# A change to a kernel

A Trainium2 kernel in Tile for eight cores. Each change is traced through the code before it is run; then its result is given, and at the end why.

## The reference

~~~python
import numpy as np
import jax
import jax.numpy as jnp
def _softmax(x, axis=-1):
    return jax.nn.softmax(x, axis=axis)
def _gelu(x):
    return jax.nn.gelu(x, approximate=True)
def _silu(x):
    return jax.nn.silu(x)
def _sigmoid(x):
    return jax.nn.sigmoid(x)
def _layernorm(x, axis=-1, eps=1e-05):
    m = jnp.mean(x, axis=axis, keepdims=True)
    v = jnp.var(x, axis=axis, keepdims=True)
    return (x - m) / jnp.sqrt(v + eps)
def _scatter_add(tgt, idx, src, axis=0):
    return tgt.at[idx].add(src)
def _segment_sum(src, seg, n):
    return jax.ops.segment_sum(src, seg, n)
kernel_name = 'mk_prb_d1_jaxref_r4_77c99b'
def setup_float32(seed: int=0):
    np.random.seed(seed)
    _w = jnp.asarray
    def _L0_attn_setup():
        import jax, jax.numpy as jnp
        import numpy as np
        B, N, D = (2, 512, 256)
        H, WS = (16, 128)
        DH = D // H
        HALF = WS // 2
        key = jax.random.key(0)
        ks = jax.random.split(key, 5)
        return {'x': jax.random.normal(ks[0], (B, N, D), dtype=jnp.float32), 'Wqkv': jax.random.normal(ks[1], (D, 3 * D), dtype=jnp.float32) * 0.02, 'bqkv': jax.random.normal(ks[2], (3 * D,), dtype=jnp.float32) * 0.02, 'Wout': jax.random.normal(ks[3], (D, D), dtype=jnp.float32) * 0.02, 'bout': jax.random.normal(ks[4], (D,), dtype=jnp.float32) * 0.02}
    _L0_attn_in = _L0_attn_setup()
    def _L0_ffn_setup():
        import jax, jax.numpy as jnp
        import numpy as np
        NEG_INF = -1e+30
        def _moe_forward(x, router_w, router_b, w1, b1, w2, b2, top_k=2):
            B, S, D = x.shape
            E = router_w.shape[1]
            logits = jnp.einsum('bsd,de->bse', x, router_w) + router_b
            top_vals, top_idx = jax.lax.top_k(logits, top_k)
            keep = jax.nn.one_hot(top_idx, E, dtype=logits.dtype).sum(-2) > 0
            sparse_logits = jnp.where(keep, logits, NEG_INF)
            gating = jax.nn.softmax(sparse_logits, axis=-1)
            xf = x.reshape(-1, D)
            gf = gating.reshape(-1, E)
            h = jax.nn.relu(jnp.einsum('td,edh->eth', xf, w1) + b1[:, None, :])
            y = jnp.einsum('eth,ehd->etd', h, w2) + b2[:, None, :]
            out = jnp.einsum('etd,te->td', y, gf)
            return out.reshape(B, S, D)
        key = jax.random.key(0)
        ks = jax.random.split(key, 5)
        B, S, D, E, H = (2, 512, 256, 8, 1024)
        scale = 0.02
        return {'x': jax.random.normal(ks[0], (B, S, D), dtype=jnp.float32), 'router_w': jax.random.normal(ks[1], (D, E), dtype=jnp.float32) * scale, 'router_b': jnp.zeros((E,), dtype=jnp.float32), 'w1': jax.random.normal(ks[2], (E, D, H), dtype=jnp.float32) * scale, 'b1': jnp.zeros((E, H), dtype=jnp.float32), 'w2': jax.random.normal(ks[3], (E, H, D), dtype=jnp.float32) * scale, 'b2': jnp.zeros((E, D), dtype=jnp.float32)}
    _L0_ffn_in = _L0_ffn_setup()
    _d = {'L0_attn_x': _L0_attn_in['x'], 'L0_attn_Wqkv': _L0_attn_in['Wqkv'], 'L0_attn_bqkv': _L0_attn_in['bqkv'], 'L0_attn_Wout': _L0_attn_in['Wout'], 'L0_attn_bout': _L0_attn_in['bout'], 'L0_ffn_router_w': _L0_ffn_in['router_w'], 'L0_ffn_router_b': _L0_ffn_in['router_b'], 'L0_ffn_w1': _L0_ffn_in['w1'], 'L0_ffn_b1': _L0_ffn_in['b1'], 'L0_ffn_w2': _L0_ffn_in['w2'], 'L0_ffn_b2': _L0_ffn_in['b2']}
    _x0 = _d['L0_attn_x']
    _d['L0_attn_x'] = jax.random.normal(jax.random.fold_in(jax.random.key(0), 1), (8, 512, 256), dtype=_x0.dtype)
    del _x0
    return _d
def reference_float32(L0_attn_x, L0_attn_Wqkv, L0_attn_bqkv, L0_attn_Wout, L0_attn_bout, L0_ffn_router_w, L0_ffn_router_b, L0_ffn_w1, L0_ffn_b1, L0_ffn_w2, L0_ffn_b2):
    def _L0_attn_ref(x, Wqkv, bqkv, Wout, bout):
        import jax, jax.numpy as jnp
        import numpy as np
        B, N, D = (2, 512, 256)
        H, WS = (16, 128)
        DH = D // H
        HALF = WS // 2
        b, n, d = x.shape
        scale = DH ** (-0.5)
        qkv = x @ Wqkv + bqkv
        q, k, v = jnp.split(qkv, 3, axis=-1)
        def heads(t):
            return t.reshape(b, n, H, DH).transpose(0, 2, 1, 3)
        q, k, v = (heads(q), heads(k), heads(v))
        scores = jnp.einsum('bhid,bhjd->bhij', q, k) * scale
        idx = jnp.arange(n)
        band = jnp.abs(idx[:, None] - idx[None, :]) <= HALF
        neg = jnp.asarray(jnp.finfo(scores.dtype).min, scores.dtype)
        scores = jnp.where(band[None, None], scores, neg)
        attn = jax.nn.softmax(scores, axis=-1)
        out = jnp.einsum('bhij,bhjd->bhid', attn, v)
        out = out.transpose(0, 2, 1, 3).reshape(b, n, d)
        return out @ Wout + bout
    def _L0_ffn_ref(x, router_w, router_b, w1, b1, w2, b2):
        import jax, jax.numpy as jnp
        import numpy as np
        NEG_INF = -1e+30
        def _moe_forward(x, router_w, router_b, w1, b1, w2, b2, top_k=2):
            B, S, D = x.shape
            E = router_w.shape[1]
            logits = jnp.einsum('bsd,de->bse', x, router_w) + router_b
            top_vals, top_idx = jax.lax.top_k(logits, top_k)
            keep = jax.nn.one_hot(top_idx, E, dtype=logits.dtype).sum(-2) > 0
            sparse_logits = jnp.where(keep, logits, NEG_INF)
            gating = jax.nn.softmax(sparse_logits, axis=-1)
            xf = x.reshape(-1, D)
            gf = gating.reshape(-1, E)
            h = jax.nn.relu(jnp.einsum('td,edh->eth', xf, w1) + b1[:, None, :])
            y = jnp.einsum('eth,ehd->etd', h, w2) + b2[:, None, :]
            out = jnp.einsum('etd,te->td', y, gf)
            return out.reshape(B, S, D)
        return _moe_forward(x, router_w, router_b, w1, b1, w2, b2, top_k=2)
    x = L0_attn_x
    xn = _layernorm(x, axis=-1)
    x = x + _L0_attn_ref(xn, L0_attn_Wqkv, L0_attn_bqkv, L0_attn_Wout, L0_attn_bout) + _L0_ffn_ref(xn, L0_ffn_router_w, L0_ffn_router_b, L0_ffn_w1, L0_ffn_b1, L0_ffn_w2, L0_ffn_b2)
    return x
_drawn_inputs = setup_float32
def setup_float32(seed=0):
    import zlib
    import numpy as np
    out = dict(_drawn_inputs(seed))
    spreads = {'L0_ffn_router_b': (0.0, 0.303), 'L0_ffn_b1': (0.0, 0.537), 'L0_ffn_b2': (0.0, 0.1)}
    factors = {'L0_attn_Wqkv': 6.085, 'L0_attn_bqkv': 7.665, 'L0_attn_Wout': 5.009, 'L0_attn_bout': 2.933}
    for name, (base, spread) in spreads.items():
        noise = np.random.default_rng([zlib.crc32(name.encode()), seed]).standard_normal(out[name].shape)
        drawn = base * np.exp(spread * noise) if base else spread * noise
        out[name] = jnp.asarray(drawn.astype(out[name].dtype))
    for name, factor in factors.items():
        out[name] = (out[name] * factor).astype(out[name].dtype)
    return out
def setup_inputs():
    return {k: jnp.asarray(v).astype(jnp.bfloat16) for k, v in setup_float32(0).items()}
def reference(**inputs):
    out = reference_float32(**{k: v.astype(jnp.float32) for k, v in inputs.items()})
    return jax.tree.map(lambda v: v.astype(jnp.bfloat16), out)
~~~

## The kernel

This version passes the check below.

~~~python
import numpy as np
import concourse.bass as bass
import concourse.tile as tile
from concourse import mybir
from concourse.libnrt import (
    PhysicalAddress,
    get_dma_mask_from_physical,
    logical_to_physical_core_id,
)
from concourse.kernels.custom_comms.operand import DstId, remote_transfer
F32 = mybir.dt.float32
BF = mybir.dt.bfloat16
U32 = mybir.dt.uint32
AF = mybir.ActivationFunctionType
OP = mybir.AluOpType
AX = mybir.AxisListType
NE = 8
def input_shard_spec():
    return {"L0_attn_x": (("core_a", "core_b", "hbm"), None, None)}
def kernel(tc, ins, outs):
    nc = tc.nc
    x = ins["L0_attn_x"]
    wqkv, bqkv = ins["L0_attn_Wqkv"], ins["L0_attn_bqkv"]
    wout, bout = ins["L0_attn_Wout"], ins["L0_attn_bout"]
    rw, rb = ins["L0_ffn_router_w"], ins["L0_ffn_router_b"]
    w1, b1, w2, b2 = ins["L0_ffn_w1"], ins["L0_ffn_b1"], ins["L0_ffn_w2"], ins["L0_ffn_b2"]
    out = outs[0]
    p = np.arange(128)
    c64 = np.arange(64)
    maskLR = np.stack([c64[None, :] >= (p % 64)[:, None], c64[None, :] <= (p % 64)[:, None]], 1)
    hm = np.stack([(p % 32) // 16 == 0, (p % 32) // 16 == 1], 1)
    ones32 = (np.arange(32)[None, :] // 16) == (p // 64)[:, None]
    ident = np.eye(128)
    cf = np.concatenate(
        [maskLR.reshape(128, 128), hm, ones32, ident, np.tile(np.arange(8), (128, 1))], 1
    ).astype(np.float32)
    NCF = cf.shape[1]
    cf_d = nc.inline_tensor(cf)
    with tc.sbuf_pool(name="sb", bufs=1) as sb, tc.psum_pool(name="ps", bufs=1) as psp, tc.sbuf_pool(
        name="wk", bufs=2
    ) as wk, tc.sbuf_pool(name="wt", bufs=3) as wt:
        xt = sb.tile([128, 4, 256], BF, name="xt")
        nc.sync.dma_start(out=xt[:], in_=x[0].rearrange("(t p) d -> p t d", p=128))
        cft = sb.tile([128, NCF], F32, name="cft")
        nc.scalar.dma_start(out=cft[:], in_=cf_d[:])
        wq_s = sb.tile([128, 2, 768], BF, name="wq_s")
        nc.scalar.dma_start(out=wq_s[:], in_=wqkv[:, :].rearrange("(k p) n -> p k n", p=128))
        rw_s = sb.tile([128, 2, 8], BF, name="rw_s")
        nc.sync.dma_start(out=rw_s[:], in_=rw[:, :].rearrange("(k p) n -> p k n", p=128))
        bqk_s = sb.tile([128, 4], BF, name="bqk_s")
        nc.sync.dma_start(out=bqk_s[:], in_=bqkv[0:512].rearrange("(k p) -> p k", p=128))
        bvb_s = sb.tile([128, 256], BF, name="bvb_s")
        nc.sync.dma_start(out=bvb_s[:], in_=bqkv[512:768].unsqueeze(0).broadcast_to([128, 256]))
        rbb_s = sb.tile([128, 8], BF, name="rbb_s")
        nc.sync.dma_start(out=rbb_s[:], in_=rb[:].unsqueeze(0).broadcast_to([128, 8]))
        wo_s = sb.tile([128, 2, 256], BF, name="wo_s")
        nc.sync.dma_start(out=wo_s[:], in_=wout[:, :].rearrange("(k p) n -> p k n", p=128))
        b29 = sb.tile([9, 256], BF, name="b29")
        nc.sync.dma_start(out=b29[0:8, :], in_=b2[:, :])
        nc.sync.dma_start(out=b29[8:9, :], in_=bout[:].unsqueeze(0))
        b1r = sb.tile([64, 128], BF, name="b1r")
        nc.sync.dma_start(out=b1r[:], in_=b1[:, :].rearrange("e (c p) -> (e c) p", p=128))
        identb = sb.tile([128, 128], BF, name="identb")
        mlr = sb.tile([128, 2, 64], BF, name="mlr")
        on32 = sb.tile([128, 32], BF, name="on32")
        nc.vector.tensor_copy(mlr[:].rearrange("p a b -> p (a b)"), cft[:, 0:128])
        hmf = cft[:, 128:130]
        nc.vector.tensor_copy(on32[:], cft[:, 130:162])
        nc.vector.tensor_copy(identb[:], cft[:, 162:290])
        iota8 = cft[:, 290:298]
        bqkf = sb.tile([128, 4], F32, name="bqkf")
        nc.vector.tensor_copy(bqkf[:], bqk_s[:])
        kbm = sb.tile([128, 2, 2], F32, name="kbm")
        for m in range(2):
            nc.vector.tensor_scalar(kbm[:, m, :], hmf, bqkf[:, 2 + m : 3 + m], None, OP.mult)
        xn = sb.tile([128, 4, 256], BF, name="xn")
        st = sb.tile([128, 4, 6], F32, name="st")
        mv = sb.tile([128, 4, 2], F32, name="mv")
        rstd = sb.tile([128, 4], F32, name="rstd")
        epst = sb.tile([128, 1], F32, name="epst")
        nc.vector.memset(epst[:], 1e-5)
        for t in range(4):
            nc.vector.bn_stats(st[:, t, :], xt[:, t, :])
            nc.vector.bn_aggr(mv[:, t, :], st[:, t, :])
        nc.scalar.activation(rstd[:], mv[:, :, 1], AF.Ln, bias=epst[:])
        nc.scalar.activation(rstd[:], rstd[:], AF.Exp, scale=-0.5)
        for t in range(4):
            nc.vector.tensor_scalar(xn[:, t, :], xt[:, t, :], mv[:, t, 0:1], rstd[:, t : t + 1], OP.subtract, OP.mult)
        xnT = sb.tile([128, 2, 512], BF, name="xnT")
        for k in range(2):
            pt = psp.tile([128, 512], BF, name="pt", tag="a", bufs=2)
            for t in range(4):
                nc.tensor.transpose(pt[:, t * 128 : (t + 1) * 128], xn[:, t, k * 128 : (k + 1) * 128], identb[:])
            nc.vector.tensor_copy(xnT[:, k, :], pt[:])
        pl = psp.tile([128, 4, 8], F32, name="pl", tag="a", bufs=2)
        for t in range(4):
            for k in range(2):
                nc.tensor.matmul(pl[:, t, :], xnT[:, k, t * 128 : (t + 1) * 128], rw_s[:, k, :], start=(k == 0), stop=(k == 1))
        lg = sb.tile([128, 4, 8], F32, name="lg")
        nc.vector.tensor_tensor(lg[:], pl[:], rbb_s[:].unsqueeze(1).broadcast_to([128, 4, 8]), OP.add)
        mx = sb.tile([128, 4, 8], F32, name="mx")
        mi = sb.tile([128, 4, 8], U32, name="mi")
        for t in range(4):
            nc.vector.max(mx[:, t, :], lg[:, t, :])
            nc.vector.max_index(mi[:, t, :], mx[:, t, :], lg[:, t, :])
        mif = sb.tile([128, 4, 2], F32, name="mif")
        nc.vector.tensor_copy(mif[:], mi[:, :, 0:2])
        gd = sb.tile([128, 4], F32, name="gd")
        nc.vector.tensor_tensor(gd[:], mx[:, :, 1], mx[:, :, 0], OP.subtract)
        gt = sb.tile([128, 4], F32, name="gt")
        nc.scalar.activation(gt[:], gd[:], AF.Exp)
        g1 = sb.tile([128, 4, 2], F32, name="g1")
        gs = sb.tile([128, 4], F32, name="gs")
        nc.vector.tensor_scalar(gs[:], gt[:], 1.0, None, OP.add)
        nc.vector.reciprocal(g1[:, :, 0], gs[:])
        nc.vector.tensor_tensor(g1[:, :, 1], gt[:], g1[:, :, 0], OP.mult)
        oh = sb.tile([128, 4, 2, 8], F32, name="oh")
        for k in range(2):
            nc.vector.tensor_tensor(
                oh[:, :, k, :],
                iota8.unsqueeze(1).broadcast_to([128, 4, 8]),
                mif[:, :, k].unsqueeze(2).broadcast_to([128, 4, 8]),
                OP.is_equal,
            )
        G = sb.tile([128, 4, 9], F32, name="G")
        tmpg = sb.tile([128, 4, 8], F32, name="tmpg")
        nc.vector.tensor_tensor(tmpg[:], oh[:, :, 0, :], g1[:, :, 0].unsqueeze(2).broadcast_to([128, 4, 8]), OP.mult)
        nc.vector.tensor_tensor(G[:, :, 0:8], oh[:, :, 1, :], g1[:, :, 1].unsqueeze(2).broadcast_to([128, 4, 8]), OP.mult)
        nc.vector.tensor_tensor(G[:, :, 0:8], G[:, :, 0:8], tmpg[:], OP.add)
        nc.vector.memset(G[:, :, 8:9], 1.0)
        Gb = sb.tile([128, 4, 9], BF, name="Gb")
        nc.vector.tensor_copy(Gb[:], G[:])
        pg = psp.tile([9, 512], BF, name="pg", tag="a", bufs=2)
        for t in range(4):
            nc.tensor.transpose(pg[:, t * 128 : (t + 1) * 128], Gb[:, t, :], identb[:])
        GT = sb.tile([9, 512], BF, name="GT")
        nc.vector.tensor_copy(GT[:], pg[:])
        pb1 = psp.tile([128, 64], BF, name="pb1", tag="a", bufs=2)
        nc.tensor.transpose(pb1[:], b1r[:], identb[0:64, 0:64])
        b1T = sb.tile([128, 64], F32, name="b1T")
        nc.vector.tensor_copy(b1T[:], pb1[:])
        qT = sb.tile([128, 2, 512], BF, name="qT")
        Kbd = sb.tile([128, 2, 8, 2, 64], BF, name="Kbd")
        for m in range(2):
            pq = psp.tile([128, 512], F32, name="pq", tag="a", bufs=2)
            for k in range(2):
                nc.tensor.matmul(pq[:], wq_s[:, k, m * 128 : (m + 1) * 128], xnT[:, k, :], start=(k == 0), stop=(k == 1))
            nc.scalar.activation(qT[:, m, :], pq[:], AF.Identity, bias=bqkf[:, m : m + 1])
            pk = psp.tile([128, 512], F32, name="pk", tag="a", bufs=2)
            for k in range(2):
                nc.tensor.matmul(pk[:], wq_s[:, k, 256 + m * 128 : 256 + (m + 1) * 128], xnT[:, k, :], start=(k == 0), stop=(k == 1))
            for e in range(2):
                nc.vector.tensor_scalar(
                    Kbd[:, m, :, e, :],
                    pk[:].rearrange("p (b c) -> p b c", b=8),
                    hmf[:, e : e + 1],
                    kbm[:, m, e : e + 1],
                    OP.mult,
                    OP.add,
                )
        Vbd = sb.tile([128, 8, 8, 32], BF, name="Vbd")
        nc.gpsimd.memset(Vbd[:], 0.0)
        xnTd = sb.tile([128, 2, 8, 2, 64], BF, name="xnTd")
        for e in range(2):
            nc.gpsimd.tensor_copy(xnTd[:, :, :, e, :], xnT[:].rearrange("p k (b c) -> p k b c", c=64))
        for bb in range(4):
            pv = psp.tile([128, 2, 256], F32, name="pv", tag="a", bufs=2)
            for j in range(2):
                for k in range(2):
                    nc.tensor.matmul(pv[:, j, :], xnTd[:, k, 2 * bb + j, :, :], wq_s[:, k, 512:768], start=(k == 0), stop=(k == 1))
            for e in range(2):
                for j in range(2):
                    ps_ = slice(64 * e, 64 * e + 64)
                    nc.vector.tensor_tensor(
                        Vbd[ps_, 2 * bb + j, :, 16 * e : 16 * e + 16],
                        pv[ps_, j, :].rearrange("p (r e d) -> p r e d", e=2, d=16)[:, :, e, :],
                        bvb_s[ps_, :].rearrange("p (r e d) -> p r e d", e=2, d=16)[:, :, e, :],
                        OP.add,
                    )
        P = sb.tile([128, 2, 8, 4, 192], BF, name="P")
        nc.gpsimd.memset(P[:, :, 0, :, 0:64], 0.0)
        nc.gpsimd.memset(P[:, :, 7, :, 128:192], 0.0)
        aT = sb.tile([128, 2, 512], BF, name="aT")
        def win(kb):
            lo = 64 if kb == 0 else 0
            hi = 128 if kb == 7 else 192
            return lo, hi
        for m in range(2):
            num = psp.tile([128, 512], F32, name="num", tag="num")
            den = psp.tile([128, 512], F32, name="den", tag="den")
            for kc in range(4):
                for rr in range(2):
                    s_ = psp.tile([128, 2, 512], F32, name="s_", tag="s", bufs=2)
                    for r2 in range(2):
                        r = 2 * rr + r2
                        for j in range(2):
                            kb = 2 * kc + j
                            lo, hi = win(kb)
                            q0 = 64 * kb - 64 + lo
                            nc.tensor.matmul(
                                s_[:, r2, j * 192 + lo : j * 192 + hi],
                                Kbd[32 * r : 32 * r + 32, m, kb, :, :],
                                qT[32 * r : 32 * r + 32, m, q0 : q0 + hi - lo],
                                start=True,
                                stop=True,
                            )
                    if kc in (1, 2):
                        nc.scalar.activation(
                            P[:, m, 2 * kc : 2 * kc + 2, 2 * rr : 2 * rr + 2, :].rearrange("p b r c -> p r b c"),
                            s_[:, :, 0:384].rearrange("p r (b c) -> p r b c", b=2),
                            AF.Exp,
                            scale=0.25,
                        )
                    else:
                        for j in range(2):
                            kb = 2 * kc + j
                            lo, hi = win(kb)
                            nc.scalar.activation(
                                P[:, m, kb, 2 * rr : 2 * rr + 2, lo:hi],
                                s_[:, :, j * 192 + lo : j * 192 + hi],
                                AF.Exp,
                                scale=0.25,
                            )
                pm = P[:, m, 2 * kc : 2 * kc + 2, :, :].rearrange("p b r (s c) -> p (b r) s c", c=64)[:, :, 0:3:2, :]
                nc.vector.tensor_tensor(pm, pm, mlr[:].unsqueeze(1).broadcast_to([128, 8, 2, 64]), OP.mult)
                for j in range(2):
                    kb = 2 * kc + j
                    lo, hi = win(kb)
                    q0 = 64 * kb - 64 + lo
                    for dst, wsrc in ((num, None), (den, on32)):
                        for r in range(4):
                            nc.tensor.matmul(
                                dst[32 * r : 32 * r + 32, q0 : q0 + hi - lo],
                                Vbd[:, kb, 4 * m + r, :] if wsrc is None else on32[:],
                                P[:, m, kb, r, lo:hi],
                                start=(kb == 0),
                                stop=(kb == 7),
                                skip_group_check=True,
                                tile_position=(0, 32 * r),
                            )
            rec = wk.tile([128, 512], F32, name="rec")
            nc.vector.reciprocal(rec[:], den[:])
            nc.vector.tensor_tensor(aT[:, m, :], num[:], rec[:], OP.mult)
        acc = sb.tile([128, 4, 256], F32, name="acc")
        for t in range(4):
            po = psp.tile([128, 256], F32, name="po", tag="a", bufs=2)
            ts_ = slice(t * 128, (t + 1) * 128)
            for m in range(2):
                nc.tensor.matmul(po[:], aT[:, m, ts_], wo_s[:, m, :], start=(m == 0), stop=False)
            nc.tensor.matmul(po[:], GT[:, ts_], b29[:], start=False, stop=True)
            nc.vector.tensor_tensor(acc[:, t, :], po[:], xt[:, t, :], OP.add)
        for e in range(NE):
            w1t = wt.tile([128, 2, 1024], BF, name="w1t")
            nc.sync.dma_start(out=w1t[:], in_=w1[e].rearrange("(k p) h -> p k h", p=128))
            w2t = wt.tile([128, 8, 256], BF, name="w2t")
            nc.scalar.dma_start(out=w2t[:], in_=w2[e].rearrange("(c p) d -> p c d", p=128))
            hT = wk.tile([128, 8, 512], BF, name="hT")
            for c in range(8):
                ph = psp.tile([128, 512], F32, name="ph", tag="s", bufs=2)
                for k in range(2):
                    nc.tensor.matmul(ph[:], w1t[:, k, c * 128 : (c + 1) * 128], xnT[:, k, :], start=(k == 0), stop=(k == 1))
                nc.scalar.activation(hT[:, c, :], ph[:], AF.Relu, bias=b1T[:, e * 8 + c : e * 8 + c + 1])
            for t in range(4):
                py = psp.tile([128, 256], F32, name="py", tag="a", bufs=2)
                for c in range(8):
                    nc.tensor.matmul(py[:], hT[:, c, t * 128 : (t + 1) * 128], w2t[:, c, :], start=(c == 0), stop=(c == 7))
                nc.vector.scalar_tensor_tensor(acc[:, t, :], py[:], G[:, t, e : e + 1], acc[:, t, :], OP.mult, OP.add)
        mine = sb.tile([128, 4, 256], BF, name="mine")
        nc.vector.tensor_copy(mine[:], acc[:])
        every = sb.tile([128, 8, 1024], BF, name="every")
        gather_to_rank0(tc, out, every, mine)
def gather_to_rank0(tc, out, every, mine):
    nc = tc.nc
    ov = out[:, :, :].rearrange("r (t p) d -> p r t d", p=128)
    with tc.collective(replica_groups=[list(range(8))], shared_outs=[every[:]], sems=1) as cc:
        (sem,) = cc.sems
        for arm in tc.SwitchCoreId([mybir.EngineType.Pool, mybir.EngineType.SP], n=512):
            rank = arm.logical % 8
            dst = logical_to_physical_core_id((arm.logical - rank) % 128, arm.node_id_4, trn_type="TRN2")
            pa = PhysicalAddress.from_phys(dst)
            mask = get_dma_mask_from_physical(arm.pa.phys, dst)
            if rank != 0:
                cc.remote_dma_fused(
                    [
                        remote_transfer(
                            dst_ids=[DstId(rid=pa.rid, pnc=pa.pnc)],
                            dma_engine_mask=mask,
                            remote_sem=sem.sem,
                            src=mine[:].rearrange("p t d -> p (t d)"),
                            dst=every[:, rank, :],
                        )
                    ]
                )
            else:
                cc.wait_entry_barrier(synchronizes=[every[:]])
                total = 0
                for r in range(1, 8):
                    src = logical_to_physical_core_id((arm.logical + r) % 128, arm.node_id_4, trn_type="TRN2")
                    total += bin(get_dma_mask_from_physical(src, dst)).count("1")
                nc.sync.dma_start(out=ov[:, 0, :, :], in_=mine[:])
                cc.wait_inc(sem, total, acquire=[every[:]])
                nc.sync.dma_start(
                    out=ov[:, 1:8, :, :], in_=every[:, 1:8, :].rearrange("p r (t d) -> p r t d", t=4)
                )
~~~

## The check

Each version is built for the chip and then run in the instruction-level simulator with its race detector on. The run must end, and the outputs must be finite and agree with the reference within bounds. A version can fail by a data race, a semaphore race, a deadlock, NaN or inf, wrong values, a read of memory that it has not written, or a refusal by the build. The simulator fills memory that was never written with NaN and refuses most reads of bytes that still belong to an earlier tile. Tile gives a tile its slot at its first write; tiles of one tag take their slots in the order in which the code first writes them, while other ready work may be reordered; a deadlock over slots is found when the kernel is built.

## Change 1, to the kernel above

~~~diff
--- before.py
+++ after.py
@@ -11,6 +11,8 @@
 F32 = mybir.dt.float32
 BF = mybir.dt.bfloat16
 U32 = mybir.dt.uint32
+I32 = mybir.dt.int32
+F16 = mybir.dt.float16
 AF = mybir.ActivationFunctionType
 OP = mybir.AluOpType
 AX = mybir.AxisListType
@@ -36,6 +38,11 @@
     ).astype(np.float32)
     NCF = cf.shape[1]
     cf_d = nc.inline_tensor(cf)
+    tri = (p[:, None] < p[None, :]).astype(np.float32)
+    cbf = np.concatenate([np.tile(np.arange(1024), (128, 1)), tri, np.ones((128, 128))], 1).astype(np.float16)
+    cb_d = nc.inline_tensor(cbf)
+    ci = np.stack([p + 128 * t for t in range(8)], 1).astype(np.float32)
+    ci_d = nc.inline_tensor(ci)
     with tc.sbuf_pool(name="sb", bufs=1) as sb, tc.psum_pool(name="ps", bufs=1) as psp, tc.sbuf_pool(
         name="wk", bufs=2
     ) as wk, tc.sbuf_pool(name="wt", bufs=3) as wt:
@@ -43,6 +50,13 @@
         nc.sync.dma_start(out=xt[:], in_=x[0].rearrange("(t p) d -> p t d", p=128))
         cft = sb.tile([128, NCF], F32, name="cft")
         nc.scalar.dma_start(out=cft[:], in_=cf_d[:])
+        cbt = sb.tile([128, 1280], F16, name="cbt")
+        nc.sync.dma_start(out=cbt[:], in_=cb_d[:])
+        iota = cbt[:, 0:1024]
+        tri_s = cbt[:, 1024:1152]
+        one_s = cbt[:, 1152:1280]
+        cit = sb.tile([128, 8], F32, name="cit")
+        nc.sync.dma_start(out=cit[:], in_=ci_d[:])
         wq_s = sb.tile([128, 2, 768], BF, name="wq_s")
         nc.scalar.dma_start(out=wq_s[:], in_=wqkv[:, :].rearrange("(k p) n -> p k n", p=128))
         rw_s = sb.tile([128, 2, 8], BF, name="rw_s")
@@ -135,6 +149,61 @@
             nc.tensor.transpose(pg[:, t * 128 : (t + 1) * 128], Gb[:, t, :], identb[:])
         GT = sb.tile([9, 512], BF, name="GT")
         nc.vector.tensor_copy(GT[:], pg[:])
+        msk = sb.tile([128, 4, 8], F16, name="msk")
+        nc.vector.tensor_tensor(msk[:], oh[:, :, 0, :], oh[:, :, 1, :], OP.add)
+        pp = psp.tile([128, 5, 8], F32, name="pp", tag="a", bufs=2)
+        for t in range(5):
+            for u in range(min(t + 1, 4)):
+                nc.tensor.matmul(
+                    pp[:, t, :], tri_s if u == t else one_s, msk[:, u, :], start=(u == 0), stop=(u == min(t, 3))
+                )
+        cnt = sb.tile([128, 8], F32, name="cnt")
+        nc.vector.tensor_copy(cnt[:], pp[:, 4, :])
+        inc = sb.tile([128, 8], F32, name="inc")
+        on8 = sb.tile([128, 8], F32, name="on8")
+        nc.vector.memset(on8[:], 1.0)
+        nc.vector.tensor_tensor_scan(inc[:], on8[:], cnt[:], 0.0, OP.mult, OP.add)
+        exc = sb.tile([128, 8], F32, name="exc")
+        nc.vector.tensor_tensor(exc[:], inc[:], cnt[:], OP.subtract)
+        ri = sb.tile([128, 16], I32, name="ri")
+        nc.vector.tensor_scalar(ri[:, 0:8], cnt[:], 1.0, None, OP.max)
+        nc.vector.tensor_copy(ri[:, 8:16], exc[:])
+        base = sb.tile([128, 4, 8], F32, name="base")
+        nc.vector.tensor_tensor(base[:], pp[:, 0:4, :], exc[:].unsqueeze(1).broadcast_to([128, 4, 8]), OP.add)
+        prod = sb.tile([128, 4, 2, 8], F32, name="prod")
+        nc.vector.tensor_tensor(prod[:], oh[:], base[:].unsqueeze(2).broadcast_to([128, 4, 2, 8]), OP.mult)
+        slot = sb.tile([128, 4, 2], F32, name="slot")
+        nc.vector.tensor_reduce(slot[:], prod[:], AX.X, OP.add)
+        info = sb.tile([128, 4, 4], F16, name="info")
+        nc.vector.tensor_copy(info[:, :, 0], cit[:, 0:4])
+        nc.vector.tensor_copy(info[:, :, 1], slot[:, :, 0])
+        nc.vector.tensor_copy(info[:, :, 2], g1[:, :, 1])
+        nc.vector.tensor_tensor(info[:, :, 3], g1[:, :, 0], g1[:, :, 1], OP.subtract)
+        OH = sb.tile([128, 4, 1024], BF, name="OH")
+        for t in range(4):
+            nc.vector.tensor_scalar(OH[:, t, :], iota, slot[:, t, 0:1], None, OP.is_equal)
+            nc.vector.scalar_tensor_tensor(OH[:, t, :], iota, slot[:, t, 1:2], OH[:, t, :], OP.is_equal, OP.add)
+        psi = psp.tile([128, 8, 4], F32, name="psi", tag="a", bufs=2)
+        for j in range(8):
+            for t in range(4):
+                nc.tensor.matmul(psi[:, j, :], OH[:, t, j * 128 : (j + 1) * 128], info[:, t, :], start=(t == 0), stop=(t == 3))
+        si = sb.tile([128, 8, 4], F32, name="si")
+        nc.vector.tensor_copy(si[:], psi[:])
+        gsel = sb.tile([128, 8], F32, name="gsel")
+        nc.vector.tensor_tensor(gsel[:], si[:, :, 1], cit[:], OP.is_equal)
+        nc.vector.tensor_tensor(gsel[:], gsel[:], si[:, :, 3], OP.mult)
+        nc.vector.tensor_tensor(gsel[:], gsel[:], si[:, :, 2], OP.add)
+        Pc = sb.tile([128, 8, 512], BF, name="Pc")
+        for j in range(8):
+            nc.vector.tensor_scalar(Pc[:, j, :], iota[:, 0:512], si[:, j, 0:1], gsel[:, j : j + 1], OP.is_equal, OP.mult)
+        xg = sb.tile([128, 2, 1536], BF, name="xg")
+        nc.gpsimd.memset(xg[:, :, 1024:1536], 0.0)
+        for k in range(2):
+            for h in range(2):
+                px = psp.tile([128, 512], F32, name="px", tag="a", bufs=2)
+                for t in range(4):
+                    nc.tensor.matmul(px[:], xn[:, t, k * 128 : (k + 1) * 128], OH[:, t, h * 512 : (h + 1) * 512], start=(t == 0), stop=(t == 3))
+                nc.scalar.copy(xg[:, k, h * 512 : (h + 1) * 512], px[:])
         pb1 = psp.tile([128, 64], BF, name="pb1", tag="a", bufs=2)
         nc.tensor.transpose(pb1[:], b1r[:], identb[0:64, 0:64])
         b1T = sb.tile([128, 64], F32, name="b1T")
@@ -177,96 +246,139 @@
                         bvb_s[ps_, :].rearrange("p (r e d) -> p r e d", e=2, d=16)[:, :, e, :],
                         OP.add,
                     )
-        P = sb.tile([128, 2, 8, 4, 192], BF, name="P")
-        nc.gpsimd.memset(P[:, :, 0, :, 0:64], 0.0)
-        nc.gpsimd.memset(P[:, :, 7, :, 128:192], 0.0)
-        aT = sb.tile([128, 2, 512], BF, name="aT")
-        def win(kb):
-            lo = 64 if kb == 0 else 0
-            hi = 128 if kb == 7 else 192
-            return lo, hi
-        for m in range(2):
-            num = psp.tile([128, 512], F32, name="num", tag="num")
-            den = psp.tile([128, 512], F32, name="den", tag="den")
-            for kc in range(4):
-                for rr in range(2):
-                    s_ = psp.tile([128, 2, 512], F32, name="s_", tag="s", bufs=2)
-                    for r2 in range(2):
-                        r = 2 * rr + r2
-                        for j in range(2):
-                            kb = 2 * kc + j
-                            lo, hi = win(kb)
-                            q0 = 64 * kb - 64 + lo
-                            nc.tensor.matmul(
-                                s_[:, r2, j * 192 + lo : j * 192 + hi],
-                                Kbd[32 * r : 32 * r + 32, m, kb, :, :],
-                                qT[32 * r : 32 * r + 32, m, q0 : q0 + hi - lo],
-                                start=True,
-                                stop=True,
-                            )
-                    if kc in (1, 2):
-                        nc.scalar.activation(
-                            P[:, m, 2 * kc : 2 * kc + 2, 2 * rr : 2 * rr + 2, :].rearrange("p b r c -> p r b c"),
-                            s_[:, :, 0:384].rearrange("p r (b c) -> p r b c", b=2),
-                            AF.Exp,
-                            scale=0.25,
-                        )
-                    else:
-                        for j in range(2):
-                            kb = 2 * kc + j
-                            lo, hi = win(kb)
+        with tc.psum_pool(name="pa", bufs=1) as pa:
+            P = sb.tile([128, 2, 8, 4, 192], BF, name="P")
+            nc.gpsimd.memset(P[:, :, 0, :, 0:64], 0.0)
+            nc.gpsimd.memset(P[:, :, 7, :, 128:192], 0.0)
+            aT = sb.tile([128, 2, 512], BF, name="aT")
+            def win(kb):
+                lo = 64 if kb == 0 else 0
+                hi = 128 if kb == 7 else 192
+                return lo, hi
+            for m in range(2):
+                num = pa.tile([128, 512], F32, name="num", tag="num")
+                den = pa.tile([128, 512], F32, name="den", tag="den")
+                for kc in range(4):
+                    for rr in range(2):
+                        s_ = pa.tile([128, 2, 512], F32, name="s_", tag="s", bufs=2)
+                        for r2 in range(2):
+                            r = 2 * rr + r2
+                            for j in range(2):
+                                kb = 2 * kc + j
+                                lo, hi = win(kb)
+                                q0 = 64 * kb - 64 + lo
+                                nc.tensor.matmul(
+                                    s_[:, r2, j * 192 + lo : j * 192 + hi],
+                                    Kbd[32 * r : 32 * r + 32, m, kb, :, :],
+                                    qT[32 * r : 32 * r + 32, m, q0 : q0 + hi - lo],
+                                    start=True,
+                                    stop=True,
+                                )
+                        if kc in (1, 2):
                             nc.scalar.activation(
-                                P[:, m, kb, 2 * rr : 2 * rr + 2, lo:hi],
-                                s_[:, :, j * 192 + lo : j * 192 + hi],
+                                P[:, m, 2 * kc : 2 * kc + 2, 2 * rr : 2 * rr + 2, :].rearrange("p b r c -> p r b c"),
+                                s_[:, :, 0:384].rearrange("p r (b c) -> p r b c", b=2),
                                 AF.Exp,
                                 scale=0.25,
                             )
-                pm = P[:, m, 2 * kc : 2 * kc + 2, :, :].rearrange("p b r (s c) -> p (b r) s c", c=64)[:, :, 0:3:2, :]
-                nc.vector.tensor_tensor(pm, pm, mlr[:].unsqueeze(1).broadcast_to([128, 8, 2, 64]), OP.mult)
-                for j in range(2):
-                    kb = 2 * kc + j
-                    lo, hi = win(kb)
-                    q0 = 64 * kb - 64 + lo
-                    for dst, wsrc in ((num, None), (den, on32)):
-                        for r in range(4):
-                            nc.tensor.matmul(
-                                dst[32 * r : 32 * r + 32, q0 : q0 + hi - lo],
-                                Vbd[:, kb, 4 * m + r, :] if wsrc is None else on32[:],
-                                P[:, m, kb, r, lo:hi],
-                                start=(kb == 0),
-                                stop=(kb == 7),
-                                skip_group_check=True,
-                                tile_position=(0, 32 * r),
-                            )
-            rec = wk.tile([128, 512], F32, name="rec")
-            nc.vector.reciprocal(rec[:], den[:])
-            nc.vector.tensor_tensor(aT[:, m, :], num[:], rec[:], OP.mult)
-        acc = sb.tile([128, 4, 256], F32, name="acc")
+                        else:
+                            for j in range(2):
+                                kb = 2 * kc + j
+                                lo, hi = win(kb)
+                                nc.scalar.activation(
+                                    P[:, m, kb, 2 * rr : 2 * rr + 2, lo:hi],
+                                    s_[:, :, j * 192 + lo : j * 192 + hi],
+                                    AF.Exp,
+                                    scale=0.25,
+                                )
+                    pm = P[:, m, 2 * kc : 2 * kc + 2, :, :].rearrange("p b r (s c) -> p (b r) s c", c=64)[:, :, 0:3:2, :]
+                    nc.vector.tensor_tensor(pm, pm, mlr[:].unsqueeze(1).broadcast_to([128, 8, 2, 64]), OP.mult)
+                    for j in range(2):
+                        kb = 2 * kc + j
+                        lo, hi = win(kb)
+                        q0 = 64 * kb - 64 + lo
+                        for dst, wsrc in ((num, None), (den, on32)):
+                            for r in range(4):
+                                nc.tensor.matmul(
+                                    dst[32 * r : 32 * r + 32, q0 : q0 + hi - lo],
+                                    Vbd[:, kb, 4 * m + r, :] if wsrc is None else on32[:],
+                                    P[:, m, kb, r, lo:hi],
+                                    start=(kb == 0),
+                                    stop=(kb == 7),
+                                    skip_group_check=True,
+                                    tile_position=(0, 32 * r),
+                                )
+                rec = wk.tile([128, 512], F32, name="rec")
+                nc.vector.reciprocal(rec[:], den[:])
+                nc.vector.tensor_tensor(aT[:, m, :], num[:], rec[:], OP.mult)
+        with tc.psum_pool(name="pf", bufs=1, reuse_waits="tile") as pf:
+            pfs = [pf.tile([128, 512], F32, name=f"pf{i}") for i in range(6)]
+            yT = sb.tile([128, 2, 1536], BF, name="yT")
+            for e in range(NE):
+                w1t = wt.tile([128, 2, 1024], BF, name="w1t")
+                nc.sync.dma_start(out=w1t[:], in_=w1[e].rearrange("(k p) h -> p k h", p=128))
+                w2t = wt.tile([128, 8, 256], BF, name="w2t")
+                nc.sync.dma_start(out=w2t[:], in_=w2[e].rearrange("(c p) d -> p c d", p=128))
+                n_e = nc.tensor.value_load(ri[0:1, e : e + 1], min_val=1, max_val=512)
+                s_e = nc.gpsimd.value_load(ri[0:1, 8 + e : 9 + e], min_val=0, max_val=1024)
+                xe = wt.tile([128, 2, 512], BF, name="xe")
+                nc.gpsimd.tensor_copy(xe[:], xg[:, :, bass.ds(s_e, 512)])
+                sr = nc.tensor.shape_register(e)
+                nc.tensor.move_shape([sr], [[(1, n_e)]])
+                hT = wk.tile([128, 8, 512], BF, name="hT")
+                for c in range(8):
+                    ph = pfs[c % 4]
+                    for k in range(2):
+                        if e == 0 and k == 0 and c < 4:
+                            nc.tensor.matmul(ph[:], w1t[:, 0, c * 128 : (c + 1) * 128], xe[:, 0, :], start=True, stop=False)
+                            continue
+                        nc.tensor.matmul(
+                            ph[:].shape_from_register(sr),
+                            w1t[:, k, c * 128 : (c + 1) * 128],
+                            xe[:, k, :].shape_from_register(sr),
+                            start=(k == 0),
+                            stop=(k == 1),
+                        )
+                    bcol = b1T[:, e * 8 + c : e * 8 + c + 1]
+                    if c % 2:
+                        nc.scalar.activation(hT[:, c, :], ph[:], AF.Relu, bias=bcol)
+                    else:
+                        nc.vector.tensor_scalar(hT[:, c, :], ph[:], bcol, 0.0, OP.add, OP.max)
+                for k in range(2):
+                    py = pfs[4 + k]
+                    for c in range(8):
+                        if e == 0 and c == 0:
+                            nc.tensor.matmul(py[:], w2t[:, 0, k * 128 : (k + 1) * 128], hT[:, 0, :], start=True, stop=False)
+                            continue
+                        nc.tensor.matmul(
+                            py[:].shape_from_register(sr),
+                            w2t[:, c, k * 128 : (k + 1) * 128],
+                            hT[:, c, :].shape_from_register(sr),
+                            start=(c == 0),
+                            stop=(c == 7),
+                        )
+                    eng = nc.scalar if k else nc.vector
+                    s_k = eng.value_load(ri[0:1, 8 + e : 9 + e], min_val=0, max_val=1024)
+                    if k:
+                        nc.scalar.copy(yT[:, k, bass.ds(s_k, 512)], py[:])
+                    else:
+                        nc.vector.tensor_copy(yT[:, k, bass.ds(s_k, 512)], py[:])
+        ys = sb.tile([128, 8, 256], BF, name="ys")
+        for j in range(8):
+            pyt = psp.tile([128, 256], BF, name="pyt", tag="a", bufs=2)
+            for k in range(2):
+                nc.tensor.transpose(pyt[:, k * 128 : (k + 1) * 128], yT[:, k, j * 128 : (j + 1) * 128], identb[:])
+            nc.vector.tensor_copy(ys[:, j, :], pyt[:])
+        mine = sb.tile([128, 4, 256], BF, name="mine")
         for t in range(4):
             po = psp.tile([128, 256], F32, name="po", tag="a", bufs=2)
             ts_ = slice(t * 128, (t + 1) * 128)
             for m in range(2):
                 nc.tensor.matmul(po[:], aT[:, m, ts_], wo_s[:, m, :], start=(m == 0), stop=False)
-            nc.tensor.matmul(po[:], GT[:, ts_], b29[:], start=False, stop=True)
-            nc.vector.tensor_tensor(acc[:, t, :], po[:], xt[:, t, :], OP.add)
-        for e in range(NE):
-            w1t = wt.tile([128, 2, 1024], BF, name="w1t")
-            nc.sync.dma_start(out=w1t[:], in_=w1[e].rearrange("(k p) h -> p k h", p=128))
-            w2t = wt.tile([128, 8, 256], BF, name="w2t")
-            nc.scalar.dma_start(out=w2t[:], in_=w2[e].rearrange("(c p) d -> p c d", p=128))
-            hT = wk.tile([128, 8, 512], BF, name="hT")
-            for c in range(8):
-                ph = psp.tile([128, 512], F32, name="ph", tag="s", bufs=2)
-                for k in range(2):
-                    nc.tensor.matmul(ph[:], w1t[:, k, c * 128 : (c + 1) * 128], xnT[:, k, :], start=(k == 0), stop=(k == 1))
-                nc.scalar.activation(hT[:, c, :], ph[:], AF.Relu, bias=b1T[:, e * 8 + c : e * 8 + c + 1])
-            for t in range(4):
-                py = psp.tile([128, 256], F32, name="py", tag="a", bufs=2)
-                for c in range(8):
-                    nc.tensor.matmul(py[:], hT[:, c, t * 128 : (t + 1) * 128], w2t[:, c, :], start=(c == 0), stop=(c == 7))
-                nc.vector.scalar_tensor_tensor(acc[:, t, :], py[:], G[:, t, e : e + 1], acc[:, t, :], OP.mult, OP.add)
-        mine = sb.tile([128, 4, 256], BF, name="mine")
-        nc.vector.tensor_copy(mine[:], acc[:])
+            nc.tensor.matmul(po[:], GT[:, ts_], b29[:], start=False, stop=False)
+            for j in range(8):
+                nc.tensor.matmul(po[:], Pc[:, j, ts_], ys[:, j, :], start=False, stop=(j == 7))
+            nc.vector.tensor_tensor(mine[:, t, :], po[:], xt[:, t, :], OP.add)
         every = sb.tile([128, 8, 1024], BF, name="every")
         gather_to_rank0(tc, out, every, mine)
 def gather_to_rank0(tc, out, every, mine):
~~~

### Trace

1. Hunks, in order.
- I32 and F16 names are added, with inline constants `cbf` [128,1280] and `ci` [128,8], and tiles `cbt` and `cit` loaded on sync.
- A routing block uses `msk`, `pp`, `cnt`, `inc`, `exc`, `ri`, `base`, `slot`, `info`, `OH`, `psi`, `gsel`, `Pc` and `xg`. Its PSUM tiles use tag "a".
- Attention moves into pool `pa` (num, den, s).
- Experts move into pool `pf` with six lasting tiles, register shapes and dynamic slices into `xg` and `yT`.
- The tail has `ys` transposes, and `po` gains eight matmuls. `acc` disappears.

2. Constants. 0..1023 is exact in fp16, which has an 11-bit significand. `tri[p,m] = p < m` as lhsT gives a strict prefix count over tokens. `cit[p,j] = p + 128j` serves as token index for j<4 and as slot index for all eight columns. Both are written by DMA under those names before their first reads.

3. `pp`. At t=0, u=0 uses tri with start and stop both true. At t=2, u=0,1 use ones and u=2 uses tri with stop. At t=4, `min(t + 1, 4)` gives u=0..3, all ones, stop at u=3, which is the total. Do five groups in one bank destroy each other? They run one after another on disjoint columns. The Trainium skill's PSUM page says `first_mm` clears bits and leaves data, and no group resumes after the next starts. Nothing is lost.

4. Counts. The scan computes state = 1·state + cnt, and `exc` subtracts cnt, giving starts with `exc[0]=0`. `ri[:,0:8]` is max(cnt,1), in 1..512, since the two one-hots of a token are distinct. `ri[:,8:16]` is in 0..1024, and both ranges match the `value_load` bounds. The scan, `slot` and `base` outputs are F32, so no low-precision sum arises. `base` has one PSUM input.

5. Slots. `slot` = sum over experts of oh·(prefix+exc), a unique number in 0..1023. `OH` receives a 1 at both slots of a token through the in-place `scalar_tensor_tensor`, which adds 0 or 1 elementwise. `psi[:, j, :]` has one nonzero product per slot, so token and slot numbers come out exact. Stationary BF meets moving F16 here: is it legal? The Trainium skill does not say that two 16-bit formats may not meet; the mixture remains an unproven point. `gsel` is g1+(g0−g1) where si[...,1] equals the slot index, and g1 otherwise. `Pc[slot, token]` is then the gate at that token.

6. `xg`. xn[tokens,128 dims] transposed times OH gives [dims, slots], an exact copy of bf16 values. Columns 1024..1535 are cleared by gpsimd in SBUF. The largest dynamic window is 1024+512 = 1536, exactly the width. Tag "a" tiles pp, psi and px rotate over two slots. The last reader of pp is `base`, which is emitted before the first psi write, so no cycle over slots forms.

7. PSUM banks. psp now has only tag "a": 2 banks. `pa`: num 1, den 1, s_ 4096 B × 2 bufs = 4 banks, total 6, sum 8. After `pa` closes, pf0..pf5 take 6, sum 8 again. Their first writers wait on `pa` readers that precede them in the code and need nothing from `pf`. The exact meaning of `reuse_waits="tile"` is not printed. Attention's body is only indented, with its waits on tiles intact.

8. Do expert reads cover PSUM columns never written? At e=0, c=0..3, k=0 writes all 512 columns without a register, and k=1 adds on n_0 columns. `ph[:]` then reads 512 finite columns. At c=4, pfs[0] is reused: start on n_0 columns, with the tail stale but in the same tile. At e=7, c=7, pfs[3] likewise. For py, `e == 0 and c == 0` writes pfs[4] and pfs[5] in full. The special cases close the NaN question. The stop matmul covers fewer columns than the start, leaving a partial sum in the tail; the PSUM page allows a synchronised read of a partial sum. How the group check sees a register shape is unseen.

9. hT is written in full, [128,512], per c, alternately by vector (c even) and scalar (c odd), from PSUM with an F32 bias column. `xe` is a full 512-column gpsimd copy, SBUF to SBUF. So moving operands are fully written whatever n_e is. `sr` is distinct for each e, 0..7.

10. `yT`. Expert 0 writes columns 0..511, valid to cnt_0. Expert 1 begins at cnt_0 and replaces that tail. An empty expert writes only a tail at a start which its successor rewrites. If expert 7 is empty, s=1024 lies outside the part read later. Could the overwrite order fail? k=0 always uses vector and k=1 always scalar, and the two occupy different rows of `yT`; the Trainium skill calls both queues strict FIFO, and the accesses are tile accesses tracked for WAW. Union of valid runs is exactly 0..1023. Tails are finite: stale sums only.

11. Tail. `pyt` is BF in PSUM with BF input, full pairs. `ys[slot, 256]` is filled by k=0 and k=1. `po` starts at m=0, continues through GT and b29 (gated b2 plus bout, with G column 8 set to 1), and stops at j=7. Contribution = gate·y, and xt is added as before. With y and gates in bf16, rounding is about 0.4% of a term that was itself formed from bf16 operands.

12. Space. New tiles add about 2.5+8+8+6+6+4 KiB plus xe 3×2 KiB, beside roughly 110 KiB held before: well under 208. w2t moves to sync, an ordinary load. `acc` has no remaining reader.

13. Weighing. No certain fault was found. The riskiest new access is the full read of `ph[:]` and `py[:]` after register-shaped writes, closed by the full matmul at `e == 0`. Remaining doubt lies in mixed 16-bit operands, group checking of register shapes and the pool option. The forecast is that the version passes.

Verdict before the run: it passes the check (chance of passing: 75 in 100).

### Result

The version passed the check.

## Why change 1 passed

A near version produced NaN or inf:

~~~text
concourse.bass_interp.WorkerFailure: Worker process crashed during simulation: 1 (exit code 1), 2 (exit code 1), 3 (exit code 1), 4 (exit code 1), 5 (exit code 1), 6 (exit code 1), 7 (exit code 1), 8 (exit code 1)
Worker 1 raised bass_rust.NonfiniteError: pyt_1403 has 30976 nan elements, 94.53125%
(The other workers' errors are in this exception's `raised`, and on stderr.)
~~~

From that version to this one:

~~~diff
--- before.py
+++ after.py
@@ -161,5 +161,7 @@
         nc.vector.tensor_copy(cnt[:], pp[:, 4, :])
         inc = sb.tile([128, 8], F32, name="inc")
-        nc.vector.tensor_tensor_scan(inc[:], cft[:, NCF - 8 : NCF], cnt[:], 0.0, OP.bypass, OP.add)
+        on8 = sb.tile([128, 8], F32, name="on8")
+        nc.vector.memset(on8[:], 1.0)
+        nc.vector.tensor_tensor_scan(inc[:], on8[:], cnt[:], 0.0, OP.mult, OP.add)
         exc = sb.tile([128, 8], F32, name="exc")
         nc.vector.tensor_tensor(exc[:], inc[:], cnt[:], OP.subtract)
~~~

The change packs eight variable-length expert runs into 1024 slots. It could break most easily at the run starts. `nc.vector.tensor_tensor_scan(inc[:], on8[:], cnt[:], 0.0, OP.mult, OP.add)` with `on8` set to 1.0 gives a running sum, so `exc` holds exclusive prefix sums. Each expert's 512-column write into `yT` then begins where the previous valid run ends. The 512 tokens with two choices each fill slots 0 to 1023, so every column that the transposes read has been written.

The near version scanned with `OP.bypass` over `cft[:, NCF - 8 : NCF]`, which is the constant 0 to 7. Its message fits a bypass that yields that operand and drops the state: `inc` is then index plus count, and `exc` is 0 to 7. The last window ends at column 7 + 511 = 518. For j=4 the transposes read columns 512 to 639, of which 7 are written and 121 are not. 121 × 256 = 30976 of 32768 elements, 94.53125%, exactly the count printed for `pyt_1403`. The meaning of bypass is inferred from that count. That never-written memory holds NaN is a rule of the check.

On a chip. No chip run of this version is shown, and a pass in the simulator leaves that open.

The trace in hindsight. The forecast was right. Step 4 decided it, with "state = 1·state + cnt", and step 10 carried it to `yT`: "Union of valid runs is exactly 0..1023". Step 12 is false in "roughly 110 KiB held before": the printed tiles of the old kernel add to about 121 KiB per partition, of which `P` is 24, `every` 16, `hT` 16 and `w1t` with `w2t` 24. With about 41.4 KiB new (40.5 KiB of it in the large tiles that step 12 lists) and `acc` (4 KiB) gone, about 159 KiB remains below 208, so the conclusion stands. The pass settles, for this build and simulator, the doubts in steps 5, 7 and 8: the BF by F16 matmul, `reuse_waits="tile"` and the group check on register shapes. Those rested on unprinted behaviour.

To carry over. When variable-length runs are packed at computed offsets, evaluate the scan's two operators for the first few elements and confirm that the state is carried. Then check that the union of the dynamic writes covers every column read later.
